# A change to a kernel

A Trainium2 kernel in raw Bass. Each change is traced through the code before it is run; then its result is given, and at the end why.

## The inputs

From the reference program:

~~~python
kernel_name = 'mk_recurrent_d2_jaxref_r8_1f1211'
~~~

The reference program's inputs, by name, type and shape:

~~~text
L0_attn_x: float32 [16, 256, 128]
L0_attn_Wq: float32 [128, 1024]
L0_attn_Wk: float32 [128, 1024]
L0_attn_Wv: float32 [128, 1024]
L0_attn_Wo: float32 [1024, 128]
L0_attn_bo: float32 [128]
L0_ffn_router_DE: float32 [128, 8]
L0_ffn_w1_eDF: float32 [8, 128, 352]
L0_ffn_w3_eDF: float32 [8, 128, 352]
L0_ffn_w2_eFD: float32 [8, 352, 128]
L0_ffn_ws1_DF: float32 [128, 352]
L0_ffn_ws3_DF: float32 [128, 352]
L0_ffn_ws2_FD: float32 [352, 128]
L1_attn_Wq: float32 [128, 128]
L1_attn_bq: float32 [128]
L1_attn_Wk: float32 [128, 128]
L1_attn_bk: float32 [128]
L1_attn_Wv: float32 [128, 128]
L1_attn_bv: float32 [128]
L1_attn_Wo: float32 [128, 128]
L1_attn_bo: float32 [128]
L1_ffn_wqkv: float32 [2, 128, 1536]
L1_ffn_q_scale: float32 [2, 64]
L1_ffn_k_scale: float32 [2, 64]
L1_ffn_wo: float32 [2, 512, 128]
L1_ffn_ln_g: float32 [2, 128]
L1_ffn_ln_b: float32 [2, 128]
L1_ffn_w1: float32 [2, 128, 682]
L1_ffn_b1: float32 [2, 682]
L1_ffn_w2: float32 [2, 341, 128]
L1_ffn_b2: float32 [2, 128]
~~~

## The kernel

This version passes the check below. Parts that the changes do not touch are left out, as marked.

~~~python
import concourse.bass as bass
from concourse import mybir
from contextlib import ExitStack
FP32 = mybir.dt.float32
INT32 = mybir.dt.int32
UINT32 = mybir.dt.uint32
ALU = mybir.AluOpType
ACT = mybir.ActivationFunctionType
AX = mybir.AxisListType
P = 128
TILES = 4
SEQ = 256
NSEQ = 16
BLOCKS = NSEQ * SEQ // (TILES * P)
ALL = BLOCKS * TILES
TOK = TILES * P
HD = 64
H2 = HD // 2
INNER0 = 1024
HEADS1 = 8
INNER1 = HEADS1 * HD
QKV1 = 3 * INNER1
EXPERTS, FF = 8, 352
FCHUNKS = [(0, 128), (128, 128), (256, 96)]
SLOTS = ALL + EXPERTS
SLOT_PAIRS = SLOTS // 2
WROW = 9 * P
WRING = 6
GLU = 341
GCHUNKS = [(0, 114), (114, 114), (228, 113)]
LH, LD = 16, 8
LE = LD + 1
LCHUNKS = [(0, 6), (6, 5), (11, 5)]
# ... lines 34 to 39 stand in the diff
class Common:
    pass
class Ring:
    def __init__(self, full, done, depth):
        self.full_sem, self.done_sem, self.depth, self.at = full, done, depth, {}
        self.order, self.lane, self.count = [], {}, {}
    def add(self, name, lane=0):
        self.at[name] = len(self.at)
        self.order.append(name)
        before = sum(1 for x in self.count if self.lane[x] == lane)
        self.lane[name], self.count[name] = lane, before + 1
    def full(self, *name):
        return self.at[name] + 1
    def done(self, *name):
        return self.count[name]
    def before(self, *name):
        k = self.at[name] - self.depth
        return (self.lane[self.order[k]], self.count[self.order[k]]) if k >= 0 else (0, 0)
    def free(self, *name):
        return self.before(*name)[1]
    def slot(self, *name):
        return self.at[name] % self.depth
class Chain:
    def __init__(self, eng, sem):
        self.eng, self.sem, self.k = eng, sem, 0
    def __call__(self, ins):
        ins.then_inc(self.sem, 1)
        self.k += 1
        self.eng.wait_ge(self.sem, self.k)
class Step:
    def __init__(self, kind, b, part, i, s, n):
        self.kind, self.b, self.part, self.i, self.s, self.n = kind, b, part, i, s, n
        self.pair = n // 2
USES = {
    "xnT": {"mm": 1}, "v": {"mm": 4}, "wo": {"s": 1}, "ffn": {"s": 1, "pt": 1}, "down0": {"s": 1},
    "xT": {"mm": 1}, "qkv": {"mm": 3}, "lin": {"mm": 1}, "cum": {"mm": 1}, "oT": {"mm": 1}, "s1": {"s": 1},
    "shift": {"mm": 1}, "yT": {"mm": 1}, "glu": {"mm": 3, "s": 3}, "down1": {"s": 1}, "hT": {"mm": 1},
    "eT": {"mm": 1}, "eg": {"s": 2, "pt": 2}, "ed": {"mm": 1},
}
class Plan:
    def __init__(self):
        self.ticks, self.side = [], {}
        self.first, self.end = {}, {}
        self.todo0 = [(0, b, half, i) for b in range(BLOCKS) for half in range(2) for i in range(PAIRS)]
        self.lay_out()
    def steps(self, kind, b, part, i):
        n = sum(1 for x in self.ticks if x)
        self.first[(kind, b, part, i)] = len(self.ticks)
        for s in range(2):
            self.ticks.append(Step(kind, b, part, i, s, n + s))
        self.end[(kind, b, part, i)] = len(self.ticks) - 1
    def fill(self, ticks, pauses):
        start = len(self.ticks)
        while len(self.ticks) - start < ticks:
            at = len(self.ticks) - start
            if at in pauses or at + 1 in pauses or at + 2 > ticks or not self.todo0:
# ... lines 96 to 102 left out
    def qkv_stages(self, at, b, l):
        for t in range(TILES):
            self.put(at + t, "qkv", b, l, t)
        for t in range(TILES):
            self.put(at + t + 1, "mix", b, l, t)
            if t == TILES - 1:
                self.put(at + TILES, "rr", b, l)
            self.put(at + t + 1, "rot", b, l, t)
        self.put(at + TILES + 1, "kn", b, l)
# ... lines 112 to 114 left out
    def lay_out(self):
# ... lines 116 to 131 left out
        self.last = len(self.ticks)
        self.produce = {}
        for key, tick in self.first.items():
            st = self.ticks[tick]
            early = self.first[(*key[:3], 0)] + st.i if st.kind else tick
# ... lines 137 to 150 left out
        for b in range(BLOCKS):
            for l in range(LAYERS):
                w = self.end[(1, b, l, PAIRS - 1)] + 4
# ... lines 154 to 175 left out
            for t, at in enumerate((-1, 0, 6, 7)):
                self.put(l0 + at, "kv", b, t)
# ... lines 178 to 184 left out
        for b in range(BLOCKS):
# ... lines 186 to 194 left out
            for half in range(2):
                self.put(self.end[(0, b, half, PAIRS - 1)] + 4, "wo", 0, b, half)
            c = max(self.end[(0, b, 1, PAIRS - 1)] + 4, e_end + 3)
# ... lines 198 to 202 left out
            if b >= XRING:
                at = max(f1, self.end[(1, b - XRING, 1, PAIRS - 1)] + 12)
                assert at <= c - 2, (b, at, c)
                self.put(at, "xres", b)
# ... lines 207 to 215 left out
        self.before, xn, r = {}, 1, -1
        for tick in sorted(self.side):
            for seg in self.side[tick]:
                if seg[0] == "r":
                    self.before[seg], r = xn, seg[1]
                elif seg[0] == "xload":
                    self.before[seg], xn = r, seg[1]
# ... lines 223 to 231 left out
        last = nc.vector.bn_stats(c.stats[:, t, :], in_of(t))
    link(last)
    for t in range(TILES):
        last = nc.vector.bn_aggr(c.mv[:, t, :], c.stats[:, t, :])
# ... lines 236 to 241 left out
def buffers(nc, ctx, c):
    def sb(name, shape, kind=FP32):
        return ctx.enter_context(nc.sbuf_tensor(name, shape, kind))
    def sem(name):
        return ctx.enter_context(nc.semaphore(name))
    c.x = sb("x", [P, XRING, TILES, P])
    c.ident = sb("ident", [P, P])
    c.mask = [sb("mask0", [P, SEQ]), sb("mask1", [P, SEQ])]
    c.tri = sb("tri", [P, 4, P])
    c.rots = sb("rots", [P, LAYERS, 2, 2, 2, HD])
# ... lines 252 to 284 left out
    c.p = sb("p", [P, 4, SB])
    c.pt = sb("pt", [P, 4, SB])
    c.nmax = sb("nmax", [P, 4, 2])
    c.den = sb("den", [P, 2, 4, 2])
# ... lines 289 to 305 left out
    big = sb("big", [P, 8 * 2 * INNER1])
    c.raw = big[:, 0:2048].rearrange("p (t n) -> p t n", t=2)
    c.sq = big[:, 2048:4096].rearrange("p (t n) -> p t n", t=2)
    c.qkr = big[:, 4096:8192].rearrange("p (t n) -> p t n", t=TILES)
    c.kv = big[:, 0:2 * LH * LD * LE].rearrange("p (t n) -> p t n", t=2)
    c.pr = big[:, 2304:3168].rearrange("p (a n) -> p a n", a=2)
    c.nd = big[:, 3168:3744].rearrange("p (t n) -> p t n", t=TILES)
    c.v1 = sb("v1", [P, 2, TILES, INNER1])
    c.xa, c.xb, c.h = (sb(n, [P, TILES, P]) for n in ("xa", "xb", "h"))
    c.s_sb[0] = c.xa
    c.ss = sb("ss", [P, TILES * 2 * HEADS1])
    c.rr = sb("rr", [P, TILES * 2 * HEADS1])
    c.nrq = sb("nrq", [P, LAYERS, TILES, HEADS1])
    c.stats = sb("stats", [P, TILES, 6])
    c.mv = sb("mv", [P, TILES, 2])
    c.rstd = sb("rstd", [P, TILES])
    c.scratch = sb("scratch", [P, 2, 64])
    c.xr = big[:, 4096:8192].rearrange("p (t n) -> p t n", t=ALL)
    c.xrT = [c.xa[:, :, :].rearrange("p t n -> p (t n)"), c.xb[:, :, :].rearrange("p t n -> p (t n)")]
    c.rot = c.h[:, :, :].rearrange("p t n -> p (t n)").rearrange("p (s f a d) -> p s f a d", s=2, f=2, a=2)
    c.qks = c.s1[:, 0:2, :].rearrange("p t n -> p (t n)").rearrange("p (a l d) -> p a l d", a=2, l=LAYERS)
    q4 = c.qkb
    c.scores, c.hot, c.pa, c.pb = (q4[:, i, :].rearrange("p (t e) -> p t e", e=EXPERTS) for i in range(4))
    c.stats_all = c.xn0[:, :, :].rearrange("p t n -> p (t n)")[:, 0:6 * ALL].rearrange("p (t n) -> p t n", t=ALL)
    v9f = c.v9[:, :, :, :].rearrange("p t h e -> p (t h e)")
    c.cmp = v9f[:, 0:SLOTS * EXPERTS].rearrange("p (t e) -> p t e", e=EXPERTS)
    c.cmp8 = v9f[:, 0:ALL * EXPERTS].rearrange("p (e t) -> p e t", e=EXPERTS)
    c.few = c.mn[:, 0, :]
    c.zero = c.xn1
    c.wg = big[:, 0:WRING * WROW].rearrange("p (r n) -> p r n", r=WRING)
    free = c.v1[:, :, :, :].rearrange("p a t n -> p (a t n)")
    c.xs = free[:, 0:512].rearrange("p (a s n) -> p a s n", a=2, s=2)
    c.xgT = free[:, 512:1024].rearrange("p (a n) -> p a n", a=2)
    c.eo = free[:, 1024:1536].rearrange("p (a s n) -> p a s n", a=2, s=2)
    c.eth = ff[:, 0:2 * SB].rearrange("p (a n) -> p a n", a=2)
    c.emid = free[:, 2048:2048 + 4 * SB].rearrange("p (a n) -> p a n", a=4)
    c.ps = [ctx.enter_context(nc.psum_tensor(f"ps{i}", [P, 512], FP32)) for i in range(8)]
    c.mm_ps, c.s_ps, c.pt_ps, c.o_ps = c.ps[0:2], c.ps[2:4], c.ps[4:6], c.ps[6:8]
    c.mm_full, c.mm_done, c.s_full, c.s_done = (sem(n) for n in ("mm_full", "mm_done", "s_full", "s_done"))
    c.pt_full, c.pt_done, c.pt_done_act, c.o_done = (sem(n) for n in ("pt_full", "pt_done", "pt_done_act", "o_done"))
    c.exp_done, c.pv_done, c.rden_ready, c.rdx_ready = (sem(n) for n in ("exp_done", "pv_done", "rden_ready", "rdx_ready"))
    c.chain, c.pool_chain = sem("chain"), sem("pool_chain")
    c.const_loaded, c.wqk_loaded, c.wo_loaded, c.sh_loaded, c.p1_loaded = (
        sem(n + "_loaded") for n in ("const", "wqk", "wo", "sh", "p1"))
    c.stats_ready, c.xr_ready, c.xr_pool_ready, c.hot_ready, c.best_ready, c.best_sig, c.gate_ready, c.pos_ready = (
        sem(n) for n in ("stats_ready", "xr_ready", "xr_pool_ready", "hot_ready", "best_ready", "best_sig", "gate_ready", "pos_ready"))
    c.scores_full, c.cum_full, c.zero_ready, c.zero_filled, c.scattered = (
        sem(n) for n in ("scores_full", "cum_full", "zero_ready", "zero_filled", "scattered"))
    c.tables_ready, c.hT_zero, c.eth_ready, c.r_loaded = (sem(n) for n in ("tables_ready", "hT_zero", "eth_ready", "r_loaded"))
    c.xn0_ready, c.th_ready, c.fth_ready, c.comb_done = (sem(n) for n in ("xn0_ready", "th_ready", "fth_ready", "comb_done"))
    c.xn1_ready, c.mn_ready, c.ex_ready, c.phi_ready, c.kv_ready, c.o1_ready = (
        sem(n + "_ready") for n in ("xn1", "mn", "ex", "phi", "kv", "o1"))
    c.ss_ready, c.t2_ready, c.rot_ready, c.r_ready, c.kn_ready = (sem(n + "_ready") for n in ("ss", "t2", "rot", "r", "kn"))
    c.xag_ready, c.hn_ready, c.fin_th, c.out_ready = (sem(n) for n in ("xag_ready", "hn_ready", "fin_th", "out_ready"))
    c.rstd_ready, c.prod_ready, c.sum_ready = (sem(n + "_ready") for n in ("rstd", "prod", "sum"))
    c.x0_loaded = sem("x0_loaded")
    c.xr_loaded = [sem(f"xr_loaded{i}") for i in range(4)]
    c.x_loaded = [sem(f"x_loaded{i}") for i in range(XRING)]
    c.stored = [sem(f"stored{i}") for i in range(XRING)]
    c.xs_loaded = [sem(f"xs_loaded{i}") for i in range(2)]
    c.wg_loaded = [sem(f"wg_loaded{i}") for i in range(WRING)]
    c.eo_stored = [sem(f"eo_stored{i}") for i in range(2)]
def count_units(c, plan):
    mm, s, pt, o = (Ring(f, d, 2) for f, d in ((c.mm_full, c.mm_done), (c.s_full, c.s_done),
                                                (c.pt_full, c.pt_done), (c.pv_done, c.o_done)))
    rings = {"mm": mm, "s": s, "pt": pt}
    for i in range(BLOCKS):
        mm.add(("rT", i))
    for t in range(TILES):
        mm.add(("v", 0, 0, t))
    mm.add(("q", 0))
    mm.add(("k", 0))
    o.add(("scores",))
    o.add(("cum",))
    plan.combs, combs = {}, 0
    plan.whitened, whitened = {}, [0, 0]
    for tick in range(plan.length):
        for which, st in plan.produce.get(tick, ()):
            mm.add(("qk"[which], st.pair))
        if st := plan.step(tick):
            for h in range(2):
                s.add(("s", st.n, h))
        if st := plan.step(tick - 1):
            for h in range(2):
                pt.add(("t", st.n, h), lane=h)
# ... lines 391 to 405 left out
    return mm, s, pt, o
def last_pair(plan, kind, b, part):
    return plan.ticks[plan.end[(kind, b, part, PAIRS - 1)]].pair
# ... lines 409 to 412 left out
def tensor(nc, pe, c, plan, mm, s, pt, o):
    MM, LAST = nc.tensor.matmul, PAIRS - 1
    def mm_bank(*name):
        if mm.free(*name):
            pe.wait_ge(c.mm_done, mm.free(*name))
        return c.mm_ps[mm.slot(*name)]
    def s_bank(*name):
        if s.free(*name):
            pe.wait_ge(c.s_done, s.free(*name))
        return c.s_ps[s.slot(*name)]
    def pt_bank(*name):
        lane, n = pt.before(*name)
        if n:
            pe.wait_ge((c.pt_done, c.pt_done_act)[lane], n)
        return c.pt_ps[pt.slot(*name)]
    def to_features(bank, src):
        for t in range(TILES):
            last = nc.tensor.transpose(bank[:, t * P:(t + 1) * P], src[:, t, :], c.ident[:, :])
        last.then_inc(c.mm_full, 1)
    def values_of_tokens(b, half):
        for t in range(TILES):
            bank = mm_bank("v", b, half, t)
            MM(bank[:, :], c.xnT[:, b % 2, t * P:(t + 1) * P], c.wv[:, half * 512:(half + 1) * 512],
               start=True, stop=True).then_inc(c.mm_full, 1)
    def produce(which, st):
        bank = mm_bank("qk"[which], st.pair)
        if st.kind == 0:
            a = (st.part * PAIRS + st.i) * P
            if st.part == 0 and st.i == 0 and which == 0:
                pe.wait_ge(c.mm_done, mm.done("rT", st.b) if st.b < 2 else mm.done("xnT", st.b, 0))
            MM(bank[:, :], c.wqk[which][:, a:a + P], c.xnT[:, st.b % 2, :], start=True, stop=True).then_inc(c.mm_full, 1)
        else:
            if st.i == 0:
                g = LAYERS * st.b + st.part
                if which == 0:
                    pe.wait_ge(c.rot_ready, TILES * (g + 1))
                else:
                    pe.wait_ge(c.kn_ready, TILES * (g + 1))
            a = which * INNER1 + st.i * P
            for t in range(TILES):
                last = nc.tensor.transpose(bank[:, t * P:(t + 1) * P], c.qkr[:, t, a:a + P], c.ident[:, :])
            last.then_inc(c.mm_full, 1)
    def logits(st):
        if st.s == 0:
            pe.wait_ge(c.mm_done, mm.done("k", st.pair))
        banks = [s_bank("s", st.n, h) for h in range(2)]
        q, k = (c.qk[a][:, st.pair % 4, st.s * SEQ:(st.s + 1) * SEQ] for a in range(2))
# ... lines 460 to 465 stand in the diff
    def transposes(st):
        for h in range(2):
# ... lines 468 to 474 stand in the diff
        bank = c.o_ps[o.slot("o", st.pair)]
        if st.s == 0:
            pe.wait_ge(c.o_done, o.free("o", st.pair))
            if st.i == 0:
                pe.wait_ge(c.mm_done, mm.done("qkv", st.b, st.part, LAST, 2) if st.kind else mm.done("v", st.b, st.part, LAST))
        v = (c.v0, c.v1)[st.kind][:, st.part, :, :]
        pe.wait_ge(c.pt_done, pt.done("t", st.n, 0))
# ... lines 482 to 487 stand in the diff
        for h in range(2):
            f, a = HD * h, st.i * P + HD * h
            last = MM(bank[f:f + HD, q + P:q + SEQ], v[:, 2 * st.s + 1, a:a + HD], pts[h][:, SEQ:SB], start=False, stop=True)
        last.then_inc(c.pv_done, 1)
    def merge(pair):
        bank = mm_bank("m", pair)
        pe.wait_ge(c.rdx_ready, pair + 1)
        for t in range(TILES):
            last = nc.tensor.transpose(bank[:, t * P:(t + 1) * P], c.rdx[:, t * P:(t + 1) * P], c.ident[:, :])
        last.then_inc(c.mm_full, 1)
    def xnT(b):
        bank = mm_bank("xnT", b, 0)
        pe.wait_ge(c.xn0_ready, b - 1)
        to_features(bank, c.xn0)
    def v(b, half):
        pe.wait_ge(c.mm_done, mm.done("rT", b) if b < 2 else mm.done("xnT", b, 0))
        values_of_tokens(b, half)
    def wo(kind, b, part):
        bank = s_bank("wo", kind, b, part, 0)
        pe.wait_ge(c.o_done, o.done("o", last_pair(plan, kind, b, part)))
        for t in range(TILES):
            for i in range(PAIRS):
                w = c.wo1[:, part, i, :] if kind else c.wo0[:, part * PAIRS + i, :]
                last = MM(bank[:, t * P:(t + 1) * P], c.attT[kind][:, i, t * P:(t + 1) * P], w, start=i == 0, stop=i == LAST)
        last.then_inc(c.s_full, 1)
    def ffn(b, ch):
        f0, rows = FCHUNKS[ch]
        bank = s_bank("ffn", b, ch, 0)
        MM(bank[0:rows, :], c.sh1[:, f0:f0 + rows], c.xnT[:, b % 2, :], start=True, stop=True).then_inc(c.s_full, 1)
        bank = pt_bank("ffn", b, ch, 0)
        MM(bank[0:rows, :], c.sh3[:, f0:f0 + rows], c.xnT[:, b % 2, :], start=True, stop=True).then_inc(c.pt_full, 1)
    def down0(b):
        bank = s_bank("down0", b, 0)
        pe.wait_ge(c.pt_done, pt.done("ffn", b, 2, 0))
        for t in range(TILES):
            for i, (f0, rows) in enumerate(FCHUNKS):
                last = MM(bank[:, t * P:(t + 1) * P], c.th[0:rows, i, t * P:(t + 1) * P], c.sh2[0:rows, i, :],
                          start=i == 0, stop=i == 2)
        last.then_inc(c.s_full, 1)
    def route():
        pe.wait_ge(c.hot_ready, 1)
        bank = c.o_ps[o.slot("cum")]
        hot = flat(c.hot)
        MM(bank[:, 0:256], c.tri[:, 0, :], hot, start=True, stop=True)
        MM(bank[:, 256:512], c.tri[:, 1, :], hot, start=True, stop=True).then_inc(c.cum_full, 1)
    def eT(i):
        bank = mm_bank("eT", i, 0)
# ... lines 535 to 538 left out
    def eg(i):
        pe.wait_ge(c.mm_done, mm.done("eT", i, 0))
        for a in range(2):
            slot = 2 * i + a
            pe.wait_ge(c.wg_loaded[slot % WRING], 16 * (slot // WRING + 1))
            w = c.wg[:, slot % WRING, :]
            bank = s_bank("eg", i, a)
            for ch in range(3):
                last = MM(bank[:, ch * P:(ch + 1) * P], w[:, ch * P:(ch + 1) * P], c.xgT[:, i % 2, a * P:(a + 1) * P],
                          start=True, stop=True)
            last.then_inc(c.s_full, 1)
            bank = pt_bank("eg", i, a)
            for ch in range(3):
                last = MM(bank[:, ch * P:(ch + 1) * P], w[:, SB + ch * P:SB + (ch + 1) * P],
                          c.xgT[:, i % 2, a * P:(a + 1) * P], start=True, stop=True)
            last.then_inc(c.pt_full, 1)
    def ed(i):
        bank = mm_bank("ed", i, 0)
        pe.wait_ge(c.pt_done, pt.done("eg", i, 1))
        for a in range(2):
            w = c.wg[:, (2 * i + a) % WRING, :]
            for ch in range(3):
                last = MM(bank[:, a * P:(a + 1) * P], c.emid[:, (2 * i + a) % 4, ch * P:(ch + 1) * P],
                          w[:, 2 * SB + ch * P:2 * SB + (ch + 1) * P], start=ch == 0, stop=ch == 2)
        last.then_inc(c.mm_full, 1)
    def xT(b):
        bank = mm_bank("xT", b, 0)
        pe.wait_ge(c.xn1_ready, b + 1)
        to_features(bank, c.xn1)
    def lin(b, t):
        bank = mm_bank("lin", b, t, 0)
        pe.wait_ge(c.mm_done, mm.done("xT", b, 0))
        MM(bank[:, 0:3 * P], c.xT[:, t * P:(t + 1) * P], flat(c.lw), start=True, stop=True).then_inc(c.mm_full, 1)
    def qkv(b, l, t):
        pe.wait_ge(c.mm_done, mm.done("hT", b, 0) if l else mm.done("xT", b, 0))
        for i in range(3):
            bank = mm_bank("qkv", b, l, t, i)
            MM(bank[:, :], c.hT[:, t * P:(t + 1) * P], c.wqkv[:, l, i * INNER1:(i + 1) * INNER1],
               start=True, stop=True).then_inc(c.mm_full, 1)
    def cum(b, t, part):
        h0, nh = LCHUNKS[part]
        bank = mm_bank("cum", b, t, part, 0)
# ... lines 581 to 583 left out
        last = MM(bank[:, 0:n], c.tri[:, 0, :], c.kv[:, t % 2, a:a + n], start=True, stop=t % 2 == 0)
        if t % 2:
            last = MM(bank[:, 0:n], c.tri[:, 1, :], c.kv[:, 0, a:a + n], start=False, stop=True)
        last.then_inc(c.mm_full, 1)
    def oT(b):
        bank = mm_bank("oT", b, 0)
        pe.wait_ge(c.o1_ready, b + 1)
        to_features(bank, c.o1)
    def s1(b):
        bank = s_bank("s1", b, 0)
        pe.wait_ge(c.mm_done, mm.done("oT", b, 0))
        for t in range(TILES):
            last = MM(bank[:, t * P:(t + 1) * P], c.oT[:, t * P:(t + 1) * P], c.lwo[:, :], start=True, stop=True)
        last.then_inc(c.s_full, 1)
    def shift(b, l):
        bank = mm_bank("shift", b, l, 0)
        pe.wait_ge(c.s_done, s.done("wo", 1, b, l, 0))
        halves = lambda a, f: a.rearrange("p (s o) n -> p o s n", o=2)[:, :, :, f * HD:(f + 1) * HD]
        out, xa = bank[:, :].rearrange("p (t n) -> p t n", t=TILES), c.xa[:, :, :]
        MM(out[:, :, 0:HD], c.ident[:, :], xa[:, :, 0:HD], start=True, stop=True)
        out, xa = halves(out, 1), halves(xa, 1)
        MM(out[:, 0, :, :], c.tri[:, 2, :], xa[:, 0, :, :], start=True, stop=True)
        MM(out[:, 1, :, :], c.tri[:, 2, :], xa[:, 1, :, :], start=True, stop=False)
        MM(out[:, 1, :, :], c.tri[:, 3, :], xa[:, 0, :, :], start=False, stop=True).then_inc(c.mm_full, 1)
    def yT(b, l):
        bank = mm_bank("yT", b, l, 0)
        pe.wait_ge(c.hn_ready, LAYERS * b + l + 1)
        to_features(bank, c.h)
    def glu(b, l):
        pe.wait_ge(c.mm_done, mm.done("yT", b, l, 0))
        for i, (f0, rows) in enumerate(GCHUNKS):
            bank = mm_bank("glu", b, l, i)
            MM(bank[0:rows, :], c.g1[:, l, GLU + f0:GLU + f0 + rows], c.yT[:, :], start=True, stop=True).then_inc(c.mm_full, 1)
            bank = s_bank("glu", b, l, i)
            MM(bank[0:rows, :], c.g1[:, l, f0:f0 + rows], c.yT[:, :], start=True, stop=True).then_inc(c.s_full, 1)
    def down1(b, l):
        bank = s_bank("down1", b, l, 0)
        pe.wait_ge(c.s_done, s.done("glu", b, l, 2))
        for t in range(TILES):
            for i, (f0, rows) in enumerate(GCHUNKS):
                last = MM(bank[:, t * P:(t + 1) * P], c.gl[0:rows, i, t * P:(t + 1) * P], c.g2[0:rows, l, i, :],
                          start=i == 0, stop=i == 2)
        last.then_inc(c.s_full, 1)
    def hT(b):
        bank = mm_bank("hT", b, 0)
# ... lines 629 to 634 left out
    def scores(i):
        pe.wait_ge(c.mm_done, mm.done("rT", i))
        bank = c.o_ps[o.slot("scores")]
        src = c.xnT[:, i, :] if i < 2 else c.xrT[i % 2]
        for t in range(TILES):
            a = (TILES * i + t) * EXPERTS
            last = MM(bank[:, a:a + EXPERTS], src[:, t * P:(t + 1) * P], c.router[:, :], start=True, stop=True)
# ... lines 642 to 644 left out
        bank = mm_bank("rT", i)
# ... lines 646 to 655 left out
    for tick in range(plan.length):
        for which, st in plan.produce.get(tick, ()):
            produce(which, st)
        if plan.step(tick):
            logits(plan.step(tick))
        if plan.step(tick - 1):
            transposes(plan.step(tick - 1))
        if tick == 4:
            pe.wait_ge(c.wo_loaded, 16 * 2)
            pe.wait_ge(c.sh_loaded, 16 * 4)
            pe.wait_ge(c.p1_loaded, c.P1_LOADS)
        for seg in plan.side.get(tick, ()):
            if seg[0] in stage:
                stage[seg[0]](*seg[1:])
        if st := plan.step(tick - 2):
            values(st)
            if st.s == 1:
                merge(st.pair)
def scalar(nc, act, c, plan, mm, s, pt, o):
    A = nc.scalar.activation
    def mm_bank(*name):
        act.wait_ge(c.mm_full, mm.full(*name))
        return c.mm_ps[mm.slot(*name)]
    def evacuate(dst, *name):
        A(dst, mm_bank(*name)[:, :], ACT.Copy).then_inc(c.mm_done, 1)
    def shifted(bank):
        two = lambda a: a.rearrange("p (s t) -> p s t", s=2)
        A(c.hT[0:HD, :], bank[0:HD, :], ACT.Copy)
        A(two(c.hT[HD:P, :])[:, :, 1:SEQ], two(bank[HD:P, :])[:, :, 0:SEQ - 1], ACT.Copy).then_inc(c.mm_done, 1)
    def values_of_tokens(b, half):
        for t in range(TILES):
            evacuate(c.v0[:, half, t, :], "v", b, half, t)
    def produce(which, st):
        evacuate(c.qk[which][:, st.pair % 4, :], "qk"[which], st.pair)
    def exps(st):
        if st.s == 0 and st.pair >= 2:
            act.wait_ge(c.rden_ready, st.pair - 1)
        for h in range(2):
# ... lines 694 to 701 stand in the diff
            act.wait_ge(c.o_done, o.done("o", pair - 1))
        evacuate(c.rT[:, :], "m", pair)
    def copies(st):
        u = 2 * st.n + 1
# ... lines 706 to 712 stand in the diff
            act.wait_ge(c.o1_ready, b)
        A(c.qkb[:, t, :], bank[:, 0:2 * P], ACT.Copy)
        A(c.v9[:, t, :, 0:LD], bank[:, 2 * P:3 * P].rearrange("p (h d) -> p h d", h=LH), ACT.Copy).then_inc(c.mm_done, 1)
    def cum(b, t, part):
        n, u = LCHUNKS[part][1] * LD * LE, (TILES * b + t) * 3 + part
        bank = mm_bank("cum", b, t, part, 0)
        if u >= 2:
            act.wait_ge(c.sum_ready, u - 1)
        A(c.pr[:, u % 2, 0:n], bank[:, 0:n], ACT.Copy).then_inc(c.mm_done, 1)
    def xnT(b):
        evacuate(c.xnT[:, b % 2, :], "xnT", b, 0)
    def ffn(b, ch):
        rows = FCHUNKS[ch][1]
        if ch == 0 and b:
            act.wait_ge(c.comb_done, b)
        act.wait_ge(c.s_full, s.full("ffn", b, ch, 0))
        bank = c.s_ps[s.slot("ffn", b, ch, 0)]
        A(c.th[0:rows, ch, :], bank[0:rows, :], ACT.Tanh, scale=0.5).then_inc(c.th_ready, 1)
    def comb(b):
        act.wait_ge(c.s_done, s.done("down0", b, 0))
        A(c.f_th[:, :], c.f_sb[:, :], ACT.Tanh, scale=0.25).then_inc(c.fth_ready, 1)
    def eT(i):
        bank = mm_bank("eT", i, 0)
        A(c.xgT[:, i % 2, :], bank[:, 0:2 * P], ACT.Copy).then_inc(c.mm_done, 1)
    def eg(i):
        for a in range(2):
            slot = 2 * i + a
            act.wait_ge(c.s_full, s.full("eg", i, a))
            if i:
                act.wait_ge(c.pt_done, pt.done("eg", i - 1, a))
            A(c.eth[:, a, :], c.s_ps[s.slot("eg", i, a)][:, 0:SB], ACT.Tanh, scale=0.5).then_inc(c.eth_ready, 1)
    def ed(i):
        bank = mm_bank("ed", i, 0)
        if i >= 2:
            act.wait_ge(c.eo_stored[i % 2], 16 * (i // 2))
        A(flat(c.eo[:, i % 2, :, :]), bank[:, 0:2 * P], ACT.Copy).then_inc(c.mm_done, 1)
    def xT(b):
        bank = mm_bank("xT", b, 0)
        A(c.xT[:, :], bank[:, :], ACT.Copy)
        shifted(bank)
    def qkv(b, l, t):
# ... lines 754 to 758 left out
        for i in range(2):
            bank = mm_bank("qkv", b, l, t, i)
            a = i * INNER1
            A(c.sq[:, t % 2, a:a + INNER1], bank[:, :], ACT.Square)
            A(c.raw[:, t % 2, a:a + INNER1], bank[:, :], ACT.Copy).then_inc(c.mm_done, 1)
        evacuate(c.v1[:, l, t, :], "qkv", b, l, t, 2)
    def phi(b, t):
        act.wait_ge(c.mn_ready, TILES * b + t + 1)
        A(c.mn[:, t % 2, :], c.mn[:, t % 2, :], ACT.Exp).then_inc(c.ex_ready, 1)
# ... lines 768 to 771 left out
    def yT(b, l):
        bank = mm_bank("yT", b, l, 0)
        A(c.yT[:, :], bank[:, :], ACT.Identity, scale=c.ln[:, 0, l:l + 1], bias=c.ln[:, 1, l:l + 1]).then_inc(c.mm_done, 1)
    def glu(b, l):
        act.wait_ge(c.comb_done, plan.combs[("glu", b, l)])
        for i, (f0, rows) in enumerate(GCHUNKS):
            bank = mm_bank("glu", b, l, i)
            A(c.gl[0:rows, i, :], bank[0:rows, :], ACT.Gelu, bias=c.gb1[0:rows, l, 1, i:i + 1]).then_inc(c.mm_done, 1)
    def hT(b):
        shifted(mm_bank("hT", b, 0))
    def fin(b):
        act.wait_ge(c.s_done, s.done("down1", b, 1, 0))
        A(flat(c.h), flat(c.xb), ACT.Tanh, scale=0.5).then_inc(c.fin_th, 1)
    stage = {"xnT": xnT, "v": values_of_tokens, "ffn": ffn, "comb": comb, "eT": eT, "eg": eg, "ed": ed, "xT": xT,
             "qkv": qkv, "phi": phi, "oT": oT, "shift": shift, "yT": yT, "glu": glu, "hT": hT, "fin": fin, "lin": lin,
             "cum": cum}
    for i in range(BLOCKS):
        evacuate(c.xnT[:, i, :] if i < 2 else c.xrT[i % 2], "rT", i)
    values_of_tokens(0, 0)
    produce(0, plan.step(0))
    produce(1, plan.step(0))
    act.wait_ge(c.best_ready, 1)
    A(c.best[:, :], c.best[:, :], ACT.Tanh, scale=0.5).then_inc(c.best_sig, 1)
    for tick in range(plan.length):
        for which, st in plan.produce.get(tick, ()):
            produce(which, st)
        if plan.step(tick):
            exps(plan.step(tick))
        if plan.step(tick - 1):
            copies(plan.step(tick - 1))
        if tick == 4:
            act.wait_ge(c.p1_loaded, c.P1_LOADS)
            act.wait_ge(c.hT_zero, 1)
        for seg in plan.side.get(tick, ()):
            if seg[0] in stage:
                stage[seg[0]](*seg[1:])
        if (st := plan.step(tick - 2)) and st.s == 1:
            merge(st.pair)
def vector(nc, dve, c, plan, mm, s, pt, o):
    V = nc.vector
    TT, STT, TS, TR = V.tensor_tensor, V.scalar_tensor_tensor, V.tensor_scalar, V.tensor_reduce
    link = Chain(dve, c.chain)
    def s_bank(*name):
        dve.wait_ge(c.s_full, s.full(*name))
        return c.s_ps[s.slot(*name)]
    def pt_bank(*name):
        dve.wait_ge(c.pt_full, pt.full(*name))
        return c.pt_ps[pt.slot(*name)]
    def own(*name):
        dve.wait_ge(c.s_done, s.done(*name))
    four = lambda a: a.rearrange("p (t n) -> p t n", t=TILES)
    def masked(st):
        for h in range(2):
            u = 2 * st.n + h
# ... lines 826 to 835 stand in the diff
    def copies(st):
        u = 2 * st.n
# ... lines 838 to 844 stand in the diff
            dve.wait_ge(c.rdx_ready, st.pair)
        V.reciprocal(c.rden[:, :], c.den[:, st.pair % 2, :, :].rearrange("p u i -> p (u i)")).then_inc(c.rden_ready, 1)
    def scaled(st):
        dve.wait_ge(c.pv_done, st.n + 1)
        dve.wait_ge(c.mm_done, mm.done("m", st.pair))
        TT(c.attT[st.kind][:, st.i, :], c.o_ps[o.slot("o", st.pair)][:, :], c.rT[:, :], ALU.mult)\
            .then_inc(c.o_done, 1)
    def wo(kind, b, part):
        bank = four(s_bank("wo", kind, b, part, 0)[:, :])
        if kind == 0 and part == 0:
            TT(c.s_sb[b][:, :, :], bank, wide(c.bo[:, :], TILES), ALU.add).then_inc(c.s_done, 1)
        elif kind == 0:
            own("wo", 0, b, 0, 0)
            TT(c.s_sb[b][:, :, :], bank, c.s_sb[b][:, :, :], ALU.add).then_inc(c.s_done, 1)
        else:
            if part == 0:
                dve.wait_ge(c.xn1_ready, b + 1)
            else:
                own("down1", b, 0, 0)
            x = (c.xn1, c.xb)[part]
            TT(c.xa[:, :, :], bank, x[:, :, :], ALU.add).then_inc(c.s_done, 1)
    def ffn(b, ch):
        rows = FCHUNKS[ch][1]
        bank = s_bank("ffn", b, ch, 0)
        dve.wait_ge(c.th_ready, 3 * b + ch + 1)
        th = c.th[0:rows, ch, :]
        STT(out=th, in0=th, scalar=1.0, in1=bank[0:rows, :], op0=ALU.add, op1=ALU.mult).then_inc(c.s_done, 1)
        own("ffn", b, ch, 0)
        bank = pt_bank("ffn", b, ch, 0)
        TT(c.th[0:rows, ch, :], th, bank[0:rows, :], ALU.mult).then_inc(c.pt_done, 1)
    def down0(b):
        bank = s_bank("down0", b, 0)
        dve.wait_ge(c.r_loaded, 64 * (b + 1))
        TT(c.f_sb[:, :], bank[:, :], flat(c.r), ALU.add).then_inc(c.s_done, 1)
    def comb(b):
        dve.wait_ge(c.fth_ready, b + 1)
        dve.wait_ge(c.x_loaded[b % XRING], 16 * (b // XRING + 1))
        own("down0", b, 0)
        link(STT(out=c.f_sb[:, :], in0=c.f_th[:, :], scalar=1.0, in1=c.f_sb[:, :], op0=ALU.add, op1=ALU.mult))
# ... lines 884 to 887 left out
    def route():
# ... lines 889 to 891 left out
        bank = c.o_ps[o.slot("cum")]
        of_tiles = lambda a: a.rearrange("p (t e) -> p t e", e=EXPERTS)
        link(V.tensor_copy(c.pa[:, :, :], of_tiles(bank[:, 256:512])))
        link(V.tensor_copy(c.scores[:, :, :], of_tiles(bank[:, 256:512])))
        a, b = c.pa, c.pb
        for d in (1, 2, 4, 8, 16):
            link(V.tensor_copy(b[:, 0:d, :], a[:, 0:d, :]))
# ... lines 899 to 906 left out
        link(V.tensor_copy(few(1), few(0)))
        at, to = 1, 2
        for d in (1, 2, 4):
            link(V.tensor_copy(few(to)[:, 0:d], few(at)[:, 0:d]))
            link(TT(few(to)[:, d:EXPERTS], few(at)[:, d:EXPERTS], few(at)[:, 0:EXPERTS - d], ALU.add))
            at, to = to, at
        link(TT(c.cmp[:, :, :], few(at).unsqueeze(1).to_broadcast([P, SLOTS, EXPERTS]),
# ... lines 914 to 918 left out
        link(V.tensor_copy(c.wix[:, :], eid))
        link(TT(few(0), few(at), few(0), ALU.subtract))
# ... lines 921 to 929 left out
        V.tensor_copy(c.pos_i[:, :], pos).then_inc(c.pos_ready, 1)
    def tables():
        dve.wait_ge(c.p1_loaded, c.P1_LOADS)
        for l in range(LAYERS):
            for a in range(2):
                sc = lambda lo, hi: c.qks[:, a, l, lo:hi].unsqueeze(1).to_broadcast([P, 2, hi - lo])
                TT(c.rots[:, l, :, 0, a, :], c.rot[:, :, 0, a, :], sc(0, HD), ALU.mult)
                TT(c.rots[:, l, :, 1, a, 0:H2], c.rot[:, :, 1, a, 0:H2], sc(H2, HD), ALU.mult)
                last = TT(c.rots[:, l, :, 1, a, H2:HD], c.rot[:, :, 1, a, H2:HD], sc(0, H2), ALU.mult)
        last.then_inc(c.tables_ready, 1)
        dve.wait_ge(c.tables_ready, 1)
    def eg(i):
        for a in range(2):
# ... lines 943 to 945 left out
            STT(out=th, in0=th, scalar=1.0, in1=bank[:, 0:SB], op0=ALU.add, op1=ALU.mult).then_inc(c.s_done, 1)
# ... lines 947 to 950 left out
            TT(c.emid[:, (2 * i + a) % 4, :], th, bank[:, 0:SB], ALU.mult).then_inc(c.pt_done, 1)
# ... lines 952 to 980 left out
    def o1(b):
# ... lines 982 to 984 left out
        link(V.reciprocal(c.scratch[:, 1, :], c.scratch[:, 0, :]))
# ... lines 986 to 990 left out
        bank = four(s_bank("s1", b, 0)[:, :])
        TT(c.s1[:, :, :], bank, wide(c.lbo[:, :], TILES), ALU.add).then_inc(c.s_done, 1)
    def mix(b, l, t):
        dve.wait_ge(c.mm_done, mm.done("qkv", b, l, t, 1))
        at = t * 2 * HEADS1
        TR(c.ss[:, at:at + 2 * HEADS1], c.sq[:, t % 2, :].rearrange("p (g d) -> p g d", d=HD), axis=AX.X, op=ALU.add)\
# ... lines 997 to 999 left out
        link(TT(four_(c.sq[:, t % 2, :]), four_(c.raw[:, t % 2, :]),
                c.rots[:, l, t % 2, 0, :, :].unsqueeze(2).to_broadcast([P, 2, HEADS1, HD]), ALU.mult))
# ... lines 1002 to 1011 left out
    def kn(b, l):
# ... lines 1013 to 1015 left out
        for t in range(KN_VECTOR):
            k_over_norm(V, c, t).then_inc(c.kn_ready, 1)
    def glu(b, l):
        for i, (f0, rows) in enumerate(GCHUNKS):
# ... lines 1020 to 1024 left out
        bank = s_bank("down1", b, l, 0)
# ... lines 1026 to 1039 left out
    for i in range(4):
        dve.wait_ge(c.xr_loaded[i], 16)
        for t in range(8 * i, 8 * i + 8):
            last = V.bn_stats(c.stats_all[:, t, :], c.xr[:, t, :])
    link(last)
    for t in range(ALL):
        last = V.bn_aggr(c.mv_all[:, t, :], c.stats_all[:, t, :])
# ... lines 1047 to 1051 left out
    for i in range(BLOCKS):
        for t in (4 * i, 4 * i + 1):
            last = whiten(V, c.xr[:, t, :], c.xr[:, t, :], c.mv_all, c.rstd_all, t)
# ... lines 1055 to 1058 left out
    V.tensor_copy(flat(c.scores), c.o_ps[o.slot("scores")][:, 0:256]).then_inc(c.o_done, 1)
    dve.wait_ge(c.o_done, o.done("scores"))
    V.tensor_reduce(c.best[:, :], c.scores[:, :, :], axis=AX.X, op=ALU.max).then_inc(c.best_ready, 1)
# ... lines 1062 to 1082 left out
def k_over_norm(eng, c, t):
    kk = c.qkr[:, t, INNER1:2 * INNER1].rearrange("p (h d) -> p h d", h=HEADS1)
    at = (t * 2 + 1) * HEADS1
    return eng.tensor_tensor(kk, kk, c.rr[:, at:at + HEADS1].unsqueeze(2).to_broadcast([P, HEADS1, HD]), ALU.mult)
def gpsimd(nc, pool, c, plan, mm, s, pt, o, dram):
    G = nc.gpsimd
    link = Chain(pool, c.pool_chain)
    def expand(pair):
# ... lines 1091 to 1094 left out
        for sq in range(2):
            out = c.rdx[:, sq * SEQ:(sq + 1) * SEQ].rearrange("p (i h d) -> p i h d", i=2, h=2)
            last = G.tensor_copy(out, rd[:, sq, :, :].unsqueeze(3).to_broadcast([P, 2, 2, HD]))
# ... lines 1098 to 1111 left out
    def wg(i):
# ... lines 1113 to 1117 left out
        for slot in (2 * i, 2 * i + 1):
            G.indirect_dma_start(c.wg[:, slot % WRING, :], None, dram.wexp[:, :],
                                 bass.IndirectOffsetOnAxis(ap=c.wix[:, slot:slot + 1], axis=0))\
                .then_inc(c.wg_loaded[slot % WRING], 16)
    def r(b):
# ... lines 1123 to 1126 left out
        if plan.before[("r", b)] >= 2:
            pool.wait_ge(c.mm_full, mm.full("xnT", plan.before[("r", b)], 0))
# ... lines 1129 to 1182 left out
    def qkv(b, l, t):
# ... lines 1184 to 1189 left out
        tab = c.rots[:, l, t % 2, 1, :, :].unsqueeze(2).to_broadcast([P, 2, HEADS1, HD])
        G.tensor_tensor(dst[:, :, :, 0:H2], src[:, :, :, H2:HD], tab[:, :, :, 0:H2], ALU.mult)
        G.tensor_tensor(dst[:, :, :, H2:HD], src[:, :, :, 0:H2], tab[:, :, :, H2:HD], ALU.mult).then_inc(c.t2_ready, 1)
# ... lines 1193 to 1206 left out
    pool.memset(c.hT[:, SEQ:SEQ + 1], 0.0).then_inc(c.hT_zero, 1)
# ... lines 1208 to 1218 left out
def sync(nc, sp, c, plan, mm, s, pt, o, dram, w):
# ... lines 1220 to 1222 left out
    for dst, src in ((c.ident[:, :], w["c_ident"]), (c.router[:, :], w["router"]), (c.tri[:, :, :], w["c_tri"]),
                     (c.iota[:, :], w["c_iota"]), (c.col[:, :], w["c_col"]), (c.rank[:, :], w["c_rank"]),
                     (c.mask[0][:, :], w["c_mask0"]), (c.mask[1][:, :], w["c_mask1"])):
# ... lines 1226 to 1240 left out
    for i, n in enumerate("qkv"):
        loads += [(c.lw[:, i, :], w["lW" + n]), (c.lb[:, i, :], w["lb" + n].partition_broadcast(P))]
    loads += [(c.lwo[:, :], w["lWo"]), (c.lbo[:, :], w["lbo"].partition_broadcast(P))]
    for l in range(LAYERS):
        loads += [(c.qks[:, 0, l, :], w["qs"][l].partition_broadcast(P)), (c.qks[:, 1, l, :], w["ks"][l].partition_broadcast(P)),
# ... lines 1246 to 1248 left out
        for i, (f0, rows) in enumerate(GCHUNKS):
# ... lines 1250 to 1265 left out
    def xload(b):
        if b > 2:
            sp.wait_ge(c.mm_full, mm.full("xnT", b - 1, 0))
        if plan.before[("xload", b)] >= 0:
            sp.wait_ge(c.s_done, s.done("down0", plan.before[("xload", b)], 0))
# ... lines 1271 to 1291 left out
        c.CONST_LOADS = 16 * 8
        with nc.Block() as block:
            @block.sync
            def _(sp):
                sync(nc, sp, c, plan, *rings, dram, w)
            @block.tensor
            def _(pe):
                tensor(nc, pe, c, plan, *rings)
            @block.scalar
            def _(act):
                scalar(nc, act, c, plan, *rings)
            @block.vector
            def _(dve):
                vector(nc, dve, c, plan, *rings)
            @block.gpsimd
            def _(pool):
                gpsimd(nc, pool, c, plan, *rings, dram)
_INS = {
    "L0_attn_x": "x", "L0_attn_Wq": "Wq", "L0_attn_Wk": "Wk", "L0_attn_Wv": "Wv", "L0_attn_Wo": "Wo",
    "L0_attn_bo": "bo0", "L0_ffn_router_DE": "router", "L0_ffn_ws1_DF": "ws1", "L0_ffn_ws3_DF": "ws3", "L0_ffn_ws2_FD": "ws2",
    "L1_attn_Wq": "lWq", "L1_attn_bq": "lbq", "L1_attn_Wk": "lWk", "L1_attn_bk": "lbk", "L1_attn_Wv": "lWv",
    "L1_attn_bv": "lbv", "L1_attn_Wo": "lWo", "L1_attn_bo": "lbo", "L1_ffn_wqkv": "wqkv",
    "L1_ffn_q_scale": "qs", "L1_ffn_k_scale": "ks", "L1_ffn_wo": "fwo", "L1_ffn_ln_g": "lng",
    "L1_ffn_ln_b": "lnb", "L1_ffn_w1": "g1", "L1_ffn_b1": "gb1", "L1_ffn_w2": "g2", "L1_ffn_b2": "gb2",
}
_TRANSPOSED = ("lWq", "lWk", "lWv", "lWo")
def expert_rows(w1, w3, w2):
    import numpy as np
    rows = np.zeros((EXPERTS, P, WROW), np.float32)
    rows[:, :, 0:FF] = w1
    rows[:, :, SB:SB + FF] = w3
    for i, (f0, n) in enumerate(FCHUNKS):
        rows[:, 0:n, 2 * SB + i * P:2 * SB + (i + 1) * P] = w2[:, f0:f0 + n, :]
    return rows.reshape(EXPERTS * P, WROW)
def constants():
    import numpy as np
    out = {"c_ident": np.eye(P, dtype=np.float32)}
    i, j = np.arange(P)[:, None], np.arange(P)[None, :]
    far = np.float32(-1e25)
# ... lines 1331 to 1338 stand in the diff
    out["c_tri"] = np.stack([(i <= j), np.ones((P, P)), (i + 1 == j), (i == P - 1) & (j == 0)], 1).astype(np.float32)
    half = np.arange(0, HD, 2, dtype=np.float32)
    inv = (1.0 / np.float32(10000.0) ** (half / np.float32(HD))).astype(np.float32)
    t = np.arange(SEQ, dtype=np.float32)
    fr = t[:, None] * inv[None, :]
    fr = np.concatenate([fr, fr], 1)
    base = ((half + np.float32(0.4 * HD)) / np.float32(1.4 * HD)).astype(np.float32)
    sc = base[None, :] ** ((t - SEQ // 2) / np.float32(HD // 2))[:, None]
    sc = np.concatenate([sc, sc], 1)
    sign = np.concatenate([-np.ones(HD // 2), np.ones(HD // 2)]).astype(np.float32)
    rot = np.stack([np.stack([np.cos(fr) * sc, np.cos(fr) / sc], 1),
                    np.stack([np.sin(fr) * sc * sign, np.sin(fr) / sc * sign], 1)], 1).astype(np.float32)
    out["c_rot"] = np.ascontiguousarray(rot.reshape(2, P, 2, 2, HD).transpose(1, 0, 2, 3, 4))
    return out
def kernel(**inputs):
    import numpy as np
    import concourse.bacc as bacc
    from concourse.bass_utils import run_bass_kernel_spmd
    nc = bacc.Bacc("TRN2", target_bir_lowering=False, num_devices=1, dynamic_dma_scratch_size=8192)
    arrays, w = {}, {}
    for name, short in _INS.items():
        a = np.asarray(inputs[name])
        a = np.ascontiguousarray(a.T if short in _TRANSPOSED else a)
        arrays[f"in_{short}"] = a
    arrays["in_wexp"] = expert_rows(*(np.asarray(inputs["L0_ffn_" + n]) for n in ("w1_eDF", "w3_eDF", "w2_eFD")))
    for name, a in constants().items():
        arrays[f"in_{name}"] = a
    for name, a in arrays.items():
        w[name[3:]] = nc.dram_tensor(name, a.shape, mybir.dt.from_np(a.dtype), kind="ExternalInput").ap()
    dram = Common()
    dram.x_in = w.pop("x")
    dram.wexp = w.pop("wexp")
    dram.x_out = nc.dram_tensor("out_x", (NSEQ, SEQ, P), FP32, kind="ExternalOutput").ap()
    dram.xs = nc.dram_tensor("slots_in", (SLOTS * P, P), FP32).ap()
    dram.eo = nc.dram_tensor("slots_out", (SLOTS * P, P), FP32).ap()
    program(nc, Common(), w, dram)
    r = run_bass_kernel_spmd(nc, [arrays], core_ids=[0])
    return r.results[0]["out_x"]
~~~

## The check

Each version is built for the chip and then run in the instruction-level simulator with its race detector on. The run must end, and the outputs must be finite and agree with the reference within bounds. A version can fail by a data race, a semaphore race, a deadlock, NaN or inf, wrong values, a read of memory that it has not written, or a refusal by the build. The simulator fills memory that was never written with NaN and refuses most reads of bytes that still belong to an earlier tile.

## Change 1, to the kernel above

~~~diff
--- before.py
+++ after.py
@@ -34,6 +34,7 @@
 LAYERS = 2
 PAIRS = 4
 SB = 384
+SPANS = [[(0, P), (P, SB)], [(0, P), (P, SEQ)]]
 XRING = 3
 RSQRT_MAGIC = 1597463007.0
 KN_VECTOR = 2
@@ -460,6 +461,16 @@
         for h in range(2):
             f = HD * h
             MM(banks[h][:, 0:P], q[f:f + HD, 0:P], k[f:f + HD, 0:P], start=True, stop=True)
+        if st.kind:
+            m = P + HD
+            for qs, out, ks in ((P, P, P), (P, m, HD)):
+                for h in range(2):
+                    f = HD * h
+                    MM(banks[h][0:HD, out:out + HD], q[f:f + HD, qs:qs + HD], k[f:f + HD, ks:ks + HD], start=True, stop=True)
+            for h in range(2):
+                f = HD * h
+                MM(banks[h][HD:P, P:SEQ], q[f:f + HD, m:SEQ], k[f:f + HD, P:SEQ], start=True, stop=True).then_inc(c.s_full, 1)
+            return
         for h in range(2):
             f = HD * h
             MM(banks[h][:, P:SB], q[f:f + HD, P:SEQ], k[f:f + HD, :], start=True, stop=True).then_inc(c.s_full, 1)
@@ -468,7 +479,7 @@
             u = 2 * st.n + h
             bank = pt_bank("t", st.n, h)
             pe.wait_ge(c.exp_done, u + 1)
-            for j in range(3):
+            for j in range(3 - st.kind):
                 last = nc.tensor.transpose(bank[:, j * P:(j + 1) * P], c.p[:, u % 4, j * P:(j + 1) * P], c.ident[:, :])
             last.then_inc(c.pt_full, 1)
     def values(st):
@@ -482,6 +493,15 @@
         pe.wait_ge(c.pt_done_act, pt.done("t", st.n, 1))
         pts = [c.pt[:, (2 * st.n + h) % 4, :] for h in range(2)]
         q = st.s * SEQ
+        if st.kind:
+            lo, hi = slice(0, HD), slice(HD, P)
+            for keys, t, at, n in ((slice(0, P), 0, 0, P), (hi, 0, P, HD), (slice(0, P), 1, P + HD, HD), (lo, 1, P, HD)):
+                for h in range(2):
+                    f, a = HD * h, st.i * P + HD * h
+                    last = MM(bank[f:f + HD, q + at:q + at + n], v[keys, 2 * st.s + t, a:a + HD], pts[h][keys, at:at + n],
+                              start=at == 0, stop=keys == lo)
+            last.then_inc(c.pv_done, 1)
+            return
         for h in range(2):
             f, a = HD * h, st.i * P + HD * h
             MM(bank[f:f + HD, q:q + SEQ], v[:, 2 * st.s, a:a + HD], pts[h][:, 0:SEQ], start=True, stop=False)
@@ -694,8 +714,9 @@
             u = 2 * st.n + h
             act.wait_ge(c.s_done, s.done("s", st.n, h))
             den, p = c.den[:, st.pair % 2, 2 * st.s + h, :], c.p[:, u % 4, :]
+            end = SPANS[st.kind][1][1]
             A(p[:, 0:P], p[:, 0:P], ACT.Exp, bias=c.nmax[:, u % 4, 0:1], scale=-1.0, accum_out=den[:, 0:1])
-            A(p[:, P:SB], p[:, P:SB], ACT.Exp, bias=c.nmax[:, u % 4, 1:2], scale=-1.0, accum_out=den[:, 1:2])\
+            A(p[:, P:end], p[:, P:end], ACT.Exp, bias=c.nmax[:, u % 4, 1:2], scale=-1.0, accum_out=den[:, 1:2])\
                 .then_inc(c.exp_done, 1)
     def merge(pair):
         if pair:
@@ -706,7 +727,8 @@
         act.wait_ge(c.pt_full, pt.full("t", st.n, 1))
         if st.n >= 2:
             act.wait_ge(c.pv_done, st.n - 1)
-        A(c.pt[:, u % 4, :], c.pt_ps[pt.slot("t", st.n, 1)][:, 0:SB], ACT.Copy).then_inc(c.pt_done_act, 1)
+        end = SPANS[st.kind][1][1]
+        A(c.pt[:, u % 4, 0:end], c.pt_ps[pt.slot("t", st.n, 1)][:, 0:end], ACT.Copy).then_inc(c.pt_done_act, 1)
     def lin(b, t):
         bank = mm_bank("lin", b, t, 0)
         if b and t == 0:
@@ -826,10 +848,11 @@
             bank = s_bank("s", st.n, h)
             if st.n >= 2:
                 dve.wait_ge(c.pt_full, pt.full("t", st.n - 2, h))
-            for i, (a, b) in enumerate(((0, P), (P, SB))):
+            for i, (a, b) in enumerate(SPANS[st.kind]):
+                mask = c.mask[1][:, a:b] if st.kind else c.mask[0][:, P * (1 - i):SEQ]
                 g = 2 * st.s + i
                 scale = c.nrq[:, st.part, g, 2 * st.i + h:2 * st.i + h + 1] if st.kind else -0.125
-                last = V.tensor_tensor_reduce(out=c.p[:, u % 4, a:b], in0=bank[:, a:b], in1=c.mask[st.kind][:, P * (1 - i):SEQ],
+                last = V.tensor_tensor_reduce(out=c.p[:, u % 4, a:b], in0=bank[:, a:b], in1=mask,
                                               scale=scale, scalar=3e38, op0=ALU.add, op1=ALU.min,
                                               accum_out=c.nmax[:, u % 4, i:i + 1])
             last.then_inc(c.s_done, 1)
@@ -838,7 +861,8 @@
         bank = pt_bank("t", st.n, 0)
         if st.n >= 2:
             dve.wait_ge(c.pv_done, st.n - 1)
-        V.tensor_copy(c.pt[:, u % 4, :], bank[:, 0:SB]).then_inc(c.pt_done, 1)
+        end = SPANS[st.kind][1][1]
+        V.tensor_copy(c.pt[:, u % 4, 0:end], bank[:, 0:end]).then_inc(c.pt_done, 1)
     def inverse(st):
         dve.wait_ge(c.exp_done, 2 * st.n + 2)
         if st.pair:
@@ -1331,8 +1355,8 @@
     causal = np.where(j <= i, 0, far).astype(np.float32)
     out["c_mask0"] = np.concatenate([np.zeros((P, P), np.float32), causal], 1)
     near = np.where((j <= i) & (i <= j + HD), 0, far).astype(np.float32)
-    before = np.where(i + P <= j + HD, 0, far).astype(np.float32)
-    out["c_mask1"] = np.concatenate([before, near], 1)
+    turned = np.where(np.where(j < HD, j <= i, i <= j - HD), 0, far).astype(np.float32)
+    out["c_mask1"] = np.concatenate([near, np.where(i < HD, turned, near)], 1)
     out["c_rank"] = np.tile(np.arange(EXPERTS, 0, -1, dtype=np.float32), (P, 1))
     out["c_iota"] = np.tile(np.arange(SLOTS, dtype=np.float32), (P, 1))
     out["c_col"] = np.arange(P, dtype=np.float32)[:, None].copy()
~~~

### Trace

1. The hunks, in order.
 - `SPANS`: new constant. Kind 0 keeps (0,128),(128,384); kind 1 gets (0,128),(128,256).
 - `logits`: kind 1 writes 256 columns of the `s_ps` banks through 64-row pieces; `s_full`.
 - `transposes`: kind 1 does two 128-column transposes into `pt_ps`, not three.
 - `values`: kind 1 issues eight matmuls into `o_ps`; `pv_done`.
 - `exps`, both `copies`: `c.p` and `c.pt` are touched up to 256 for kind 1.
 - `masked`: spans and mask slices change by kind.
 - `constants`: `c_mask1` gets a new layout.

2. `SPANS` uses `P`, `SB` and `SEQ`, all defined above its line. `SPANS[0][1][1]` is 384 and `SPANS[1][1][1]` is 256. Kind 0 keeps its old extents.

3. Which keys does kind 1 need? The old mask lets local query i see key j of its own tile when `(j <= i) & (i <= j + HD)`, and a key of the tile before when i+128 <= j+64. For query 128 the keys are 64..128, for 191 they are 127..191, for 192 they are 128..192, and for 255 they are 191..255. So queries 128..191 need keys 64..191 only, and queries 192..255 need 128..255 only. 128 columns per query hold them all.

4. `logits`, kind 1, with m = 192. The triple (128,128,128) puts queries 128..191 against keys 128..191 in rows 0:64, columns 128..191. The triple (128,192,64) puts the same queries against keys 64..127 in rows 0:64, columns 192..255. The last matmul puts queries 192..255 against keys 128..255 in rows 64:128, columns 128..255. With the first matmul on 0..127, every cell of [128, 256] is written. `q` and `k` are slices of 256 columns by `st.s`, so 192:256 stays inside.

5. Are the partial tiles legal? Operands start at partition f = 0 or 64, both operands of a matmul alike, and outputs start at 0 or 64. The Trainium skill (TensorE page) allows tile positions at 0/32/64/96 set by those starts. Head 0 uses row tile 0 and head 1 row tile 64. Their banks differ, since `("s", n, 0)` and `("s", n, 1)` are adjacent in a ring of depth 2. No bank receives two row tiles in this function. A bank's previous user is behind `s_done`, taken by both `s_bank` calls at the start.

6. Does a `start=True` on a 64-row piece damage what is already in the bank? The PSUM page says it clears bits of the bank over the quadrants written, not data. Every logits matmul starts afresh and none accumulates, so columns 0..127 keep their values.

7. `s_full`: one increment per head, on that head's last matmul, head 0 then head 1, as the count in `s.full` needs. Matmuls complete in program order, so the increment covers all earlier pieces of that bank. The early `return` skips only the old wide matmuls and their two increments, which the new ones replace.

8. `masked`, kind 1: i=0 reads bank 0:128 with `c.mask[1][:, 0:128]`, which is `near`. i=1 reads 128:256 with the second half. All shapes are [128,128]. Kind 0 still gets `c.mask[0][:, 128:256]` and `[:, 0:256]`. For rows i < 64, `turned` has j < 64: j <= i, meaning key 128+j against query 128+i; the window bound always holds there. For j >= 64 the key is j (column 128+j holds key 64+(j-64)), and 128+i <= j+64 gives i <= j-64, which is what is written. Rows 64 and up see keys 128+j under `near`. Both halves are 128 wide and float32, so `c_mask1` remains [128,256]. Every row has an allowed key (j=0 for i < 64, the diagonal above), so no row of exponentials is empty.

9. `exps` reads `p[:, 128:256]`, just written, and sums the row into `den[:, 1:2]`. The dropped entries were masked, so the denominators agree with the old ones.

10. `transposes`: j = 0,1 write `pt_ps` 0:256, with `last` defined and incremented. The copies read 0:256 only and write `c.pt` 0:256. Does anything in kind 1 still read `pts` at 256..383? The largest slice in the new `values` branch is `at + n` = 192+64 = 256. It is closed.

11. `values`, kind 1. After the transpose, `pts` block 1 has score columns as rows. For query columns 128..191, rows 0..63 are keys 128..191 and rows 64..127 are keys 64..127.
 - (all, t=0, 0, 128): queries 0..127 with keys 0..127.
 - (hi, t=0, 128, 64): `v[64:128]` of the first tile, keys 64..127. Matches.
 - (all, t=1, 192, 64): queries 192..255 with keys 128..255. Matches.
 - (lo, t=1, 128, 64): `v[0:64]` of the second tile, keys 128..191. Matches.
 Both operands of each have the same partitions. Free columns for `st.s`=0 are 0..255, for `st.s`=1 they are 256..511, inside one bank.

12. Accumulation bits: only `at == 0` starts. For head 0 it writes partitions 0:64, clearing quadrants 0,1 for all 512 columns; head 1 clears quadrants 2,3. Then hi finds clear bits at q+128..q+191, overwrites and sets them. The all-key matmul overwrites q+192..q+255. The lo matmul finds the bits of q+128..q+191 set and adds. For `st.s`=1 the start at column 256 clears bits of the first half too, but its data stays and is not accumulated again. This is the skill's idiom of a start only on the first matmul there, with disjoint columns. `stop` has no effect on bits; `keys == lo` is true only for the fourth tuple.

13. Could hi and lo, row tiles 64 and 0, collide in one bank × quadrant? The PSUM page warns that two different row tiles of one mode there raise an error. Issue order is all h0, all h1, hi h0, hi h1, all h0, all h1, lo h0, lo h1. Between hi and lo of one head stand two 128-row matmuls, one of them on the same column tile. Those occupy both row halves, so lo is not an independent neighbour of hi. Adjacent pairs in the sequence either share rows or target different quadrants. Hi h1 and the following all-key h0 write different partitions. Bank sharing by different column tiles is allowed. The skill does not spell out a 128-row tile beside a 64-row one, but they overlap in rows; a small doubt remains.

14. `pv_done` gets one increment per step on the last matmul, lo h1, with in-order completion covering the other seven. `scaled`, the `pt` reuse waits (`pv_done >= st.n - 1`) and `merge` keep their counts. The waits on `pt_done` and `pt_done_act` stand ahead of the new branch. The `v1` wait for kind 1 is on `qkv` piece 2 of the last tile, so both partition halves are present.

15. Kind 0 and kind 1 interleave over `c.p`, `c.pt` and the banks. A kind 0 step writes all 384 columns itself before reading them, so stale columns left by kind 1 are never used.

16. Weighing: geometry, mask, bits and counts all agree. The riskiest new access is the lo matmul adding onto columns first written by hi without `start`. It is closed by `start=at==0` clearing the whole bank for those quadrants, and by the all-key matmuls between hi and lo. The forecast is a pass.

Verdict before the run: it passes the check (chance of passing: 88 in 100).

### Result

The version failed with a data race.

~~~text
PsumBankConflict: PSUM bank conflict (core 0): PE WRITE(ps6) and the earlier PE WRITE(ps6) both use PSUM bank 6, partitions 0-31, and nothing orders them: the earlier instruction is PE instruction #1359 and engine PE is only synchronized with PE instructions through #1339. PSUM collision: two Tensor Engine matmuls from different row tiles (stationary operands at SBUF partitions 64 and 0, tiling mode 64x64) write the same PSUM bank quadrant (partitions 0-63 and 0-63) without ordering. The PE array runs different row tiles of one tiling mode concurrently; on trn2 this is NRT error 1004 (PSUM_COLLISION) at 4 or more fp32 columns per matmul and silently wrong sums at 1-2 columns.
Prior Instruction I-2417 :  PE Matmult out=[dt.float32@ps6_set+128:[[512, 64], [1, 64]]] in=[dt.float32@pt_set+98432:[[1536, 64], [1, 64]], dt.float32@v1_set+262144:[[4096, 64], [1, 64]]] start_tensor_calc=False stop_tensor_calc=False tile_size=(64, 64) tile_position=(64, 0) 
Current Instruction I-2421 :  PE Matmult out=[dt.float32@ps6_set+128:[[512, 64], [1, 64]]] in=[dt.float32@pt_set+128:[[1536, 64], [1, 64]], dt.float32@v1_set+512:[[4096, 64], [1, 64]]] start_tensor_calc=False stop_tensor_calc=True tile_size=(64, 64) tile_position=(0, 0) 
~~~

## Trying a fix

The message names two matmuls into bank 6, partitions 0-63: I-2417 with operands from partition 64, tile (64, 0), and I-2421 from partition 0, tile (0, 0). Both write ps6_set+128, so they are the `hi` and `lo` tuples of head 0 with `q` = 0. Step 13 raised this pair and let the two all-key matmuls between them count as ordering, which the race detector does not credit; queue order does not separate different row tiles of one tiling mode. The fault is the change's tuple list, whose halves accumulate into the same columns. The same slip recurs one step later: `lo` of `st.s` = 0 and `hi` of `st.s` = 1 share bank and quadrants, and the step's other waits cover at most `values` of step n-2. A repair can make PE wait for completion at both handovers. The reverse one can use `pv_done`; the inner one gets its own semaphore, because more `pv_done` increments would spoil other counts.

~~~diff
--- before.py
+++ after.py
@@ -361,4 +361,5 @@
     c.rstd_ready, c.prod_ready, c.sum_ready = (sem(n + "_ready") for n in ("rstd", "prod", "sum"))
     c.x0_loaded = sem("x0_loaded")
+    c.hi_done = sem("hi_done")
     c.xr_loaded = [sem(f"xr_loaded{i}") for i in range(4)]
     c.x_loaded = [sem(f"x_loaded{i}") for i in range(XRING)]
@@ -414,4 +415,5 @@
 def tensor(nc, pe, c, plan, mm, s, pt, o):
     MM, LAST = nc.tensor.matmul, PAIRS - 1
+    hi_steps = []
     def mm_bank(*name):
         if mm.free(*name):
@@ -496,9 +498,16 @@
         if st.kind:
             lo, hi = slice(0, HD), slice(HD, P)
+            if st.s:
+                pe.wait_ge(c.pv_done, st.n)
             for keys, t, at, n in ((slice(0, P), 0, 0, P), (hi, 0, P, HD), (slice(0, P), 1, P + HD, HD), (lo, 1, P, HD)):
+                if keys == lo:
+                    pe.wait_ge(c.hi_done, len(hi_steps))
                 for h in range(2):
                     f, a = HD * h, st.i * P + HD * h
                     last = MM(bank[f:f + HD, q + at:q + at + n], v[keys, 2 * st.s + t, a:a + HD], pts[h][keys, at:at + n],
                               start=at == 0, stop=keys == lo)
+                if keys == hi:
+                    hi_steps.append(st.n)
+                    last.then_inc(c.hi_done, 1)
             last.then_inc(c.pv_done, 1)
             return
~~~

`hi_done` rises once per kind 1 step on `hi` of head 1, and in-order completion covers head 0, so `lo` starts after both. Before `st.s` = 1, `pv_done >= st.n` covers the preceding step's `lo`. Bank reuse across pairs already waits on `o_done`. Both waits are for earlier PE matmuls, so no cycle arises, and existing counts stay. One semaphore more should fit in 256. The remaining risk is a value or race fault that the first stop hid. Chance of passing: 88 in 100.

The patched version passed the check.

The run confirms that waits on `hi_done` and `pv_done` clear the reported conflict and that the counts close; the patched version was not run on a chip. The patch cures the fault with completion waits and keeps the smaller spans. Each `lo` now starts only after both `hi` matmuls of its step have completed. The `pv_done` wait, untested alone, also holds back the all-key matmuls ahead of `hi`, which the reported conflict does not ask for. By the printed order it could stand just before `hi`, but that placement was not run.

## Why change 1 failed

The PSUM page of the Trainium skill gives the rule: different row tiles may not access one bank at the same time, and software must keep them apart. Before the change every matmul of `values` took `v[:, ...]`, all 128 rows, so no two row tiles met in an `o_ps` bank. Whether `hi` and `lo` overlap on a chip across two intervening 128-row matmuls was not run.

The trace in hindsight. Step 13 asked about the exact pair and then closed it with "Between hi and lo of one head stand two 128-row matmuls", "so lo is not an independent neighbour of hi". It assumed that intervening matmuls sharing rows order the pair, and it tested only adjacent pairs. The kind 1 branch of change 1 has no `wait_ge` between `hi` and `lo`. Program-order completion, which the TensorE page does state, is not the protection that the PSUM page asks for between row tiles.

A list of all pairs, instead of adjacent ones, would also have shown the pair across a pair's two steps, since `o.slot("o", st.pair)` is the same for both. The next tick's logits and transposes are issued between those steps, but in the failing version no printed PE wait is on `pv_done`, and the waits on `pt_done` and `pt_done_act` in `transposes` and `values` reach back only to `values` of step n-2.

Step 16 repeats the false closure. The account of bits in step 12 and of key ranges in steps 3 and 11 holds.

To carry over. When a matmul is split over its contraction rows into row tiles, list every pair of different row tiles of one tiling mode that writes one bank quadrant, across steps too. Require a completion wait (direct or through another engine's waits) or an explicit drain between them, because matmuls issued in between are neither.
